# A change to a kernel

A Trainium2 kernel in raw Bass. Each change is traced through the code before it is run; then its result is given, and at the end why.

## The inputs

The reference program's inputs, by name, type and shape:

~~~text
L0_attn_x: float32 [32, 512, 256]
L0_attn_Wq: float32 [256, 256]
L0_attn_bq: float32 [256]
L0_attn_Wk: float32 [256, 256]
L0_attn_bk: float32 [256]
L0_attn_Wv: float32 [256, 256]
L0_attn_bv: float32 [256]
L0_attn_Wo: float32 [256, 256]
L0_attn_bo: float32 [256]
L0_ffn_router_w: float32 [8, 256]
L0_ffn_router_bias: float32 [8]
L0_ffn_sw1: float32 [256, 512]
L0_ffn_sw3: float32 [256, 512]
L0_ffn_sw2: float32 [512, 256]
L0_ffn_ew1: float32 [8, 256, 256]
L0_ffn_ew2: float32 [8, 256, 256]
~~~

## The kernel

This version passes the check below.

~~~python
import concourse.bass as bass
from concourse import mybir
from contextlib import ExitStack
F32 = mybir.dt.float32
F16 = mybir.dt.float16
U32 = mybir.dt.uint32
ACT = mybir.ActivationFunctionType
ALU = mybir.AluOpType
AX = mybir.AxisListType
NB, L, D = 32, 512, 256
H, DH = 16, 16
HS, HR, NE = 512, 256, 8
P = 128
NT = L // P
KT = D // P
MS = HS // P
MR = HR // P
EPS = 1e-5
WS = 64.0
SM = float(DH) ** -0.5
QK0 = 0
WV0 = QK0 + KT * 2 * D
WO0 = WV0 + KT * D
SA0 = WO0 + KT * D
SB0 = SA0 + KT * HS
SD0 = SB0 + KT * HS
EU0 = SD0 + MS * D
ED0 = EU0 + NE * KT * HR
RW0 = ED0 + NE * MR * D
WCOLS = RW0 + KT * NE
NCH = 7
CH = WCOLS // NCH
assert CH * NCH == WCOLS and CH <= 4 * L
NS = H * 2
NQ = 16
KR = 66
FIRST_HALF = (
    ["V0", "V1", "OT3", "D2", "AT0", "AT1", "D3", "WO0", "WO1", "LNO1", "D4", "D5", "LNO2", "D6", "D7", "LNC1",
     "D8", "D9", "LNC2", "D10", "D11", "XT0", "XT1"]
    + [f"D{n}" for n in range(12, 16)] + ["LNF1", "U0", "U1", "LNF2"] + [f"U{n}" for n in range(2, 14)]
    + ["LNA1", "U14", "MT", "U15", "LNA2"] + [f"S{n}" for n in range(2 * MS)]
)
BETWEEN = {1: ["XA0"], 2: ["XA1"], 3: ["RT"], 4: ["Q0"], 5: ["GATE"], 6: ["OT0"], 7: ["Q1"], 8: ["DS0"], 9: ["Q2"],
           10: ["OT1"], 11: ["DS1"], 12: ["Q3"], 13: ["D0"], 14: ["OT2"], 15: ["D1"]}
EARLY = ("DS0", "DS1", "D0", "D1")
SCORES_AT = "21101000110000000000000001110010122222212221000000000000"
def stage_of(item):
    if item[:2] in ("OT",):
        return "c" if item == "OT3" else "b"
    if item[0] == "V" or item == "MT":
        return "b"
    if item in EARLY:
        return "c"
    if item[0] == "D" or item[:3] == "LNF":
        return "d"
    if item[:2] == "XA" or item[0] == "Q" or item[:3] == "LNA":
        return "a"
    return "c"
SHIFT = {"a": 1, "b": 0, "c": -1, "d": -2}
USES_BANK = ("OT", "V", "DS", "AT", "D", "WO", "XT", "U", "S", "MT", "XA", "RT", "Q")
def uses_bank(item):
    return not item.startswith("LN") and item != "GATE"
def first_half():
    done = 0
    for n, item in enumerate(FIRST_HALF):
        upto = done + int(SCORES_AT[n])
        yield range(done, upto), item
        done = upto
    assert done == NS
class Step:
    def __init__(self, i, at, base, per):
        self.i, self.at, self.base, self.per = i, at, base, per
        self.has = {s: 0 <= at + SHIFT[s] < NB for s in SHIFT}
        self.plan, self.used = {}, [0, 0, 0]
        order = [x for _, x in first_half()] + [x for n in range(NQ) for x in BETWEEN.get(n, [])]
        n = 0
        for item in order:
            if uses_bank(item) and self.has[stage_of(item)]:
                self.plan[item] = (n % 3, self.used[n % 3])
                self.used[n % 3] += 1
                n += 1
    def count(self, stage, per, c):
        return self.i * per + (SHIFT[stage] * per + c)
    def first(self, stage):
        return self.at + SHIFT[stage] == 0
    def bank(self, item):
        return self.plan[item][0]
    def nth(self, item):
        bank, nth = self.plan[item]
        n = self.base[bank] + nth + 1
        return n if self.per is None else self.i * self.per[bank] + (n - self.at * self.per[bank])
    def refills(self, item):
        return self.base[self.plan[item][0]] + self.plan[item][1] > 0
def steps():
    base, out = [0, 0, 0], []
    for at in range(-1, NB + 2):
        s = Step(at, at, list(base), None)
        out.append(s)
        base = [b + u for b, u in zip(base, s.used)]
    return out
LOOP = (2, NB - 2)
def walk(eng, body):
    every = steps()
    for s in every:
        if s.at < LOOP[0] or s.at > LOOP[1]:
            body(s)
        elif s.at == LOOP[0]:
            with eng.Fori(LOOP[0], LOOP[1] + 1) as i:
                body(Step(i, s.at, s.base, list(s.used)))
def block_program(nc, x, wall, bqk, rows, tabs, iota, ident, zeros, out):
    ctx = ExitStack()
    with ctx:
        def sb(name, shape, dt):
            return ctx.enter_context(nc.sbuf_tensor(name, shape, dt))
        def sem(name):
            return ctx.enter_context(nc.semaphore(name))
        w_hi = sb("w_hi", [P, WCOLS], F16)
        w_lo = sb("w_lo", [P, WCOLS], F16)
        ident32 = sb("ident32", [P, P], F32)
        ident16 = sb("ident16", [P, P], F16)
        bqk_sb = sb("bqk_sb", [P, 4], F32)
        rows_sb = sb("rows_sb", [P, 2 * D + NE], F32)
        tabs_sb = sb("tabs_sb", [P, 2, L], F32)
        iota_sb = sb("iota_sb", [P, NE], F32)
        minus_half = sb("minus_half", [P, NT], F32)
        bv_b, bo_b, rb_b = rows_sb[:, 0:D], rows_sb[:, D:2 * D], rows_sb[:, 2 * D:]
        xin = sb("xin", [P, NT, D], F32)
        xnT_h = sb("xnT_h", [P, KT, L], F16)
        xnT_l = sb("xnT_l", [P, KT, L], F16)
        rope = sb("rope", [P, 2, L], F32)
        hid = rope
        rot_h = sb("rot_h", [P, 2, 2, L], F16)
        rot_l = sb("rot_l", [P, 2, 2, L], F16)
        qS = sb("qS", [P, H, L], F16)
        kS = sb("kS", [P, H, L], F16)
        vaug = sb("vaug", [P, NT, H, 32], F32)
        negm = sb("negm", [P, NT, H], F32)
        mcols = sb("mcols", [P, NT, 2 * H], F16)
        mrows = sb("mrows", [2 * H, L], F16)
        probs = sb("probs", [P, 2, 4, L], F32)
        oT = sb("oT", [P, 2, L], F32)
        recip = sb("recip", [P, 4, NT * 4], F32)
        tok = sb("tok", [P, NT, D], F32)
        cT_h = sb("cT_h", [P, KT, L], F16)
        cT_l = sb("cT_l", [P, KT, L], F16)
        x1 = sb("x1", [P, NT, D], F32)
        x1old = sb("x1old", [P, NT, D], F32)
        eh_h = sb("eh_h", [P, NE * MR, L], F16)
        eh_l = sb("eh_l", [P, NE * MR, L], F16)
        sh_h = sb("sh_h", [P, MS, L], F16)
        sh_l = sb("sh_l", [P, MS, L], F16)
        y = sb("y", [P, NT, D], F32)
        st6 = sb("st6", [P, 4, NT, 6], F32)
        mv = sb("mv", [P, 4, NT, 2], F32)
        veps = sb("veps", [P, 4, NT], F32)
        rstd = sb("rstd", [P, 4, NT], F32)
        negmean = sb("negmean", [P, 4, NT], F32)
        shift = sb("shift", [P, 4, NT], F32)
        carry = sb("carry", [P, 8], F32)
        gexp = sb("gexp", [P, NT, NE], F32)
        gs = sb("gs", [P, NT, NE], F32)
        gsel = sb("gsel", [P, NT, NE], F32)
        gtop = sb("gtop", [P, NT, NE], F32)
        gidx = sb("gidx", [P, NT, NE], U32)
        gidf = sb("gidf", [P, NT, 2], F32)
        gone = sb("gone", [P, 2, NT, NE], F32)
        gmask = sb("gmask", [P, NT, NE], F32)
        gss = sb("gss", [P, NT, NE], F32)
        gden = sb("gden", [P, 4, NT], F32)
        gtmp = sb("gtmp", [P, 2, NT, NE], F32)
        comb = sb("comb", [P, NT, NE], F32)
        psum = ctx.enter_context(nc.psum_tensor("psum", [P, 8 * L], F32))
        def pair(n):
            return psum[:, (n % 2) * 2 * L:(n % 2 + 1) * 2 * L]
        pv = psum[:, 4 * L:5 * L]
        def bank(n):
            return psum[:, (5 + n) * L:(6 + n) * L]
        w_loaded = [sem("w_loaded0"), sem("w_loaded1")]
        c_loaded = sem("c_loaded")
        c_made = sem("c_made")
        p_made = sem("p_made")
        w_hi_made = sem("w_hi_made")
        w_lo_made = sem("w_lo_made")
        x_loaded = sem("x_loaded")
        xres_loaded = sem("xres_loaded")
        x1_kept = sem("x1_kept")
        rep_done = [sem("rep_done0"), sem("rep_done1")]
        m_loaded = sem("m_loaded")
        stored = sem("stored")
        filled = [sem(f"filled{b}") for b in range(3)]
        emptied = [sem(f"emptied{b}") for b in range(3)]
        scores_full = sem("scores_full")
        scores_max = sem("scores_max")
        scoresT_full = sem("scoresT_full")
        exp_done = sem("exp_done")
        pv_done = sem("pv_done")
        oT_ready = sem("oT_ready")
        m_split = sem("m_split")
        xT_hi = sem("xT_hi")
        cT_hi = sem("cT_hi")
        rope_sum = sem("rope_sum")
        rope_hi = sem("rope_hi")
        rope_lo = sem("rope_lo")
        sh_hi = sem("sh_hi")
        h_lo = sem("h_lo")
        recip_ready = sem("recip_ready")
        ln_step = [sem(f"ln_step{k}") for k in "AOCF"]
        rstd_ready = [sem(f"rstd_ready{k}") for k in "AOCF"]
        applied = [sem(f"applied{k}") for k in "AOCF"]
        x1_ready = sem("x1_ready")
        y_ready = sem("y_ready")
        gate_step = sem("gate_step")
        A_, O_, C_, F_ = range(4)
        REP = 9 * 16
        NLN = 2 * NT + 2
        GST = 25
        block = ctx.enter_context(nc.Block())
        @block.sync
        def _(sp):
            for c in range(NCH):
                if c >= 2:
                    sp.wait_ge(w_lo_made, c - 1)
                sp.dma_start(probs[:, c % 2, :, :].rearrange("p a b -> p (a b)")[:, 0:CH],
                             wall[:, c * CH:(c + 1) * CH]).then_inc(w_loaded[c % 2], 16)
                if c == 1:
                    for dst, src in ((ident32[:, :], ident), (bqk_sb[:, :], bqk), (rows_sb[:, :], rows),
                                     (tabs_sb[:, :, :].rearrange("p a b -> p (a b)"), tabs), (iota_sb[:, :], iota)):
                        sp.dma_start(dst, src).then_inc(c_loaded, 16)
            def seq(ap, s, stage):
                n = s.i + SHIFT[stage]
                n = n if isinstance(n, int) else sp.snap(n)
                return ap[bass.ds(n, 1)].rearrange("o (p t) d -> p (o t) d", t=NT)
            def body(s):
                if s.has["a"]:
                    src = seq(x, s, "a")
                    if not s.first("a"):
                        sp.wait_ge(xT_hi, s.count("a", KT, 0))
                    sp.dma_start(xin[:, :, :], src).then_inc(x_loaded, 16)
                if s.has["d"]:
                    dst = seq(out, s, "d")
                    sp.wait_ge(y_ready, s.count("d", 1, 1))
                    sp.dma_start(dst, y[:, :, :]).then_inc(stored, 16)
                if s.has["c"]:
                    sp.wait_ge(applied[C_], s.count("c", NT, NT))
                    sp.dma_start(x1old[:, :, :], x1[:, :, :]).then_inc(x1_kept, 16)
                if s.has["b"]:
                    src = seq(x, s, "b")
                    if not s.first("b"):
                        sp.wait_ge(x1_kept, s.count("b", 16, 0))
                    sp.dma_start(x1[:, :, :], src).then_inc(xres_loaded, 16)
                    sp.wait_ge(emptied[s.bank("MT")], s.nth("MT"))
                    for r in range(2):
                        sp.dma_start(qS[64 + r:65 + r, :, :], mrows[H * r:H * (r + 1), :]).then_inc(m_loaded, 16)
                if s.has["a"]:
                    for half in range(2):
                        hs = slice(8 * half, 8 * half + 8)
                        if s.has["b"]:
                            sp.wait_ge(scoresT_full, s.count("b", 2 * NQ, NQ * (half + 1)))
                        sp.dma_start(qS[64:66, hs, :], zeros).then_inc(rep_done[half], 16)
                        sp.wait_ge(rope_lo, s.count("a", 4, 2 * half + 2))
                        for r in range(4):
                            sp.dma_start(qS[DH * r:DH * (r + 1), hs, :],
                                         (rot_h, rot_l, rot_h, rot_l)[r][:, 0, half, :]).then_inc(rep_done[half], 16)
                            sp.dma_start(kS[DH * r:DH * (r + 1), hs, :],
                                         (rot_h, rot_h, rot_l, rot_l)[r][:, 1, half, :]).then_inc(rep_done[half], 16)
            walk(sp, body)
            sp.wait_ge(stored, 16 * NB)
        @block.tensor
        def _(pe):
            mm = nc.tensor.matmul
            def three(dst, terms):
                n = 3 * len(terms)
                k = 0
                for lh, ll, rh, rl in terms:
                    for a, b in ((lh, rh), (lh, rl), (ll, rh)):
                        last = mm(dst, a, b, start=(k == 0), stop=(k == n - 1))
                        k += 1
                return last
            def claim(s, item):
                if s.refills(item):
                    pe.wait_ge(emptied[s.bank(item)], s.nth(item) - 1)
                return bank(s.bank(item)), filled[s.bank(item)]
            def features(s, item, w0, width, kts, xh, xl):
                dst, sig = claim(s, item)
                three(dst, [(w_hi[:, w0 + kt * width:w0 + kt * width + P], w_lo[:, w0 + kt * width:w0 + kt * width + P],
                             xh[:, kt, :], xl[:, kt, :]) for kt in range(kts)]).then_inc(sig, 1)
            def tokens(s, item, tp, w0, kts, xh, xl, k0=0):
                dst, sig = claim(s, item)
                for u in range(2):
                    t = 2 * tp + u
                    last = three(dst[:, u * D:(u + 1) * D],
                                 [(xh[:, k0 + k, t * P:(t + 1) * P], xl[:, k0 + k, t * P:(t + 1) * P],
                                   w_hi[:, w0 + k * D:w0 + (k + 1) * D], w_lo[:, w0 + k * D:w0 + (k + 1) * D])
                                  for k in range(kts)])
                last.then_inc(sig, 1)
            def turned(s, item, src):
                dst, sig = claim(s, item)
                for t in range(NT):
                    last = nc.tensor.transpose(dst[:, t * P:(t + 1) * P], src(t), ident32[:, :])
                last.then_inc(sig, 1)
            def scores(s, n):
                h = n // 2
                if n % 16 == 0:
                    pe.wait_ge(rep_done[n // 16], s.count("b", REP, REP))
                if n >= 2:
                    pe.wait_ge(scores_max, s.count("b", NS, n - 1))
                elif not s.first("b"):
                    pe.wait_ge(exp_done, s.count("b", NS, n - 1))
                for u in range(2):
                    q0 = (2 * (n % 2) + u) * P
                    last = mm(pair(n)[:, u * L:(u + 1) * L], qS[0:KR, h, q0:q0 + P], kS[0:KR, h, :],
                              start=True, stop=True)
                last.then_inc(scores_full, 1)
            def scoresT(s, n, p):
                g, kt = n // 4, n % 4
                m = 2 * n + p
                if m == 0:
                    pe.wait_ge(m_loaded, s.count("b", 32, 32))
                if m < 2:
                    pe.wait_ge(scores_max, s.count("b", NS, NS - 1 + m))
                else:
                    pe.wait_ge(exp_done, s.count("b", NS, m - 1))
                for u in range(2):
                    h = 4 * g + 2 * p + u
                    last = mm(pair(m)[:, u * L:(u + 1) * L], kS[0:KR, h, kt * P:(kt + 1) * P], qS[0:KR, h, :],
                              start=True, stop=True)
                last.then_inc(scoresT_full, 1)
            def weighted(s, n):
                g, kt = n // 4, n % 4
                if n == 0:
                    pe.wait_ge(emptied[s.bank("V1")], s.nth("V1"))
                if kt == 0 and not (g == 0 and s.first("b")):
                    pe.wait_ge(oT_ready, s.count("b", 4, g))
                pe.wait_ge(exp_done, s.count("b", NS, 2 * n + 2))
                for j in range(4):
                    last = mm(pv[32 * j:32 * j + 32, :], vaug[:, kt, 4 * g + j, :], probs[:, n % 2, j, :],
                              start=(kt == 0), stop=(kt == 3))
                last.then_inc(pv_done, 1)
            def item_pe(s, item):
                if item[:2] == "OT":
                    g = int(item[2:])
                    pe.wait_ge(oT_ready, s.count(stage_of(item), 4, g + 1))
                    turned(s, item, lambda t: oT[:, g % 2, t * P:(t + 1) * P])
                elif item[:2] == "AT":
                    kt = int(item[2:])
                    pe.wait_ge(emptied[s.bank("OT3")], s.nth("OT3"))
                    turned(s, item, lambda t: tok[:, t, kt * P:(kt + 1) * P])
                elif item[:2] == "XT":
                    kt = int(item[2:])
                    pe.wait_ge(applied[C_], s.count("c", NT, NT))
                    turned(s, item, lambda t: tok[:, t, kt * P:(kt + 1) * P])
                elif item[:2] == "XA":
                    kt = int(item[2:])
                    pe.wait_ge(applied[A_], s.count("a", NT, NT))
                    turned(s, item, lambda t: xin[:, t, kt * P:(kt + 1) * P])
                elif item[0] == "V":
                    tokens(s, item, int(item[1:]), WV0, KT, xnT_h, xnT_l)
                elif item[:2] == "WO":
                    for kt in range(KT):
                        pe.wait_ge(emptied[s.bank(f"AT{kt}")], s.nth(f"AT{kt}"))
                    tokens(s, item, int(item[2:]), WO0, KT, cT_h, cT_l)
                elif item[:2] == "DS":
                    pe.wait_ge(h_lo, s.count("c", NE * MR + MS, NE * MR + MS))
                    tokens(s, item, int(item[2:]), SD0, MS, sh_h, sh_l)
                elif item[0] == "D":
                    e, tp = divmod(int(item[1:]), 2)
                    tokens(s, item, tp, ED0 + e * MR * D, MR, eh_h, eh_l, MR * e)
                elif item[0] == "U":
                    e, m = divmod(int(item[1:]), MR)
                    if item == "U0":
                        for kt in range(KT):
                            pe.wait_ge(emptied[s.bank(f"XT{kt}")], s.nth(f"XT{kt}"))
                    features(s, item, EU0 + e * KT * HR + m * P, HR, KT, cT_h, cT_l)
                elif item[0] == "S":
                    m, ab = divmod(int(item[1:]), 2)
                    features(s, item, (SA0, SB0)[ab] + m * P, HS, KT, cT_h, cT_l)
                elif item[0] == "Q":
                    n = int(item[1:])
                    half, w = divmod(n, 2)
                    if n == 0:
                        for kt in range(KT):
                            pe.wait_ge(emptied[s.bank(f"XA{kt}")], s.nth(f"XA{kt}"))
                    features(s, item, QK0 + w * D + half * P, 2 * D, KT, xnT_h, xnT_l)
                elif item == "RT":
                    dst, sig = claim(s, item)
                    for t in range(NT):
                        ts = slice(t * P, (t + 1) * P)
                        k = 0
                        for kt in range(KT):
                            rw = slice(RW0 + kt * NE, RW0 + (kt + 1) * NE)
                            for a, b in ((cT_h, w_hi), (cT_h, w_lo), (cT_l, w_hi), (cT_l, w_lo)):
                                last = mm(dst[:, t * NE:(t + 1) * NE], a[:, kt, ts], b[:, rw],
                                          start=(k == 0), stop=(k == 4 * KT - 1))
                                k += 1
                    last.then_inc(sig, 1)
                elif item == "MT":
                    dst, sig = claim(s, item)
                    pe.wait_ge(m_split, s.count("b", 2, 2))
                    half = dst[:, 0:L // 2].bitcast(F16)
                    for t in range(NT):
                        last = nc.tensor.transpose(half[0:2 * H, t * P:(t + 1) * P], mcols[:, t, :], ident16[:, :])
                    last.then_inc(sig, 1)
            pe.wait_ge(c_made, 2)
            pe.wait_ge(p_made, 3)
            pe.wait_ge(w_lo_made, NCH)
            def body(s):
                for tiles, item in first_half():
                    if s.has["b"]:
                        for n in tiles:
                            scores(s, n)
                    if s.has[stage_of(item)]:
                        item_pe(s, item)
                for n in range(NQ):
                    if s.has["b"]:
                        for p in range(2):
                            scoresT(s, n, p)
                        if n >= 1:
                            weighted(s, n - 1)
                    for item in BETWEEN.get(n, []):
                        if s.has[stage_of(item)]:
                            item_pe(s, item)
                if s.has["b"]:
                    weighted(s, NQ - 1)
            walk(pe, body)
        @block.scalar
        def _(act):
            A = nc.scalar.activation
            def item_act(s, item):
                if item in ("LNO2", "LNC2", "LNF2"):
                    k = "AOCF".index(item[2])
                    dst, src = {"O": (tok, tok), "C": (tok, x1), "F": (y, y)}[item[2]]
                    act.wait_ge(rstd_ready[k], s.count(stage_of(item), 2, 2))
                    for t in range(NT):
                        A(dst[:, t, :], src[:, t, :], ACT.Identity, scale=rstd[:, k, t:t + 1],
                          bias=shift[:, k, t:t + 1]).then_inc(applied[k], 1)
                if item[:2] in ("AT", "XT", "XA"):
                    kt = int(item[2:])
                    act.wait_ge(filled[s.bank(item)], s.nth(item))
                    src = bank(s.bank(item))
                    if item[:2] == "XA":
                        if s.has["b"]:
                            act.wait_ge(emptied[s.bank("V1")], s.nth("V1"))
                        A(xnT_h[:, kt, :], src, ACT.Identity).then_inc(xT_hi, 1)
                    else:
                        if item[:2] == "XT":
                            act.wait_ge(emptied[s.bank("WO1")], s.nth("WO1"))
                        A(cT_h[:, kt, :], src, ACT.Identity).then_inc(cT_hi, 1)
                elif item[:2] == "DS":
                    tp = int(item[2:])
                    act.wait_ge(filled[s.bank(item)], s.nth(item))
                    src = bank(s.bank(item))
                    if not s.first("c"):
                        act.wait_ge(stored, s.count("c", 16, 0))
                    A(y[:, 2 * tp:2 * tp + 2, :].rearrange("p a b -> p (a b)"), src, ACT.Identity,
                      scale=1.0 / WS).then_inc(emptied[s.bank(item)], 1)
                elif item[0] == "U":
                    n = int(item[1:])
                    act.wait_ge(filled[s.bank(item)], s.nth(item))
                    src = bank(s.bank(item))
                    if n >= 2 or not s.first("c"):
                        act.wait_ge(h_lo, s.count("c", NE * MR + MS, n - 1))
                    if n == 0:
                        act.wait_ge(rope_lo, s.count("b", 4, 4) if s.has["b"] else 4 * NB)
                    A(hid[:, n % 2, :], src, ACT.Gelu, scale=1.0 / WS)
                    A(eh_h[:, n, :], src, ACT.Gelu, scale=1.0 / WS).then_inc(emptied[s.bank(item)], 1)
                elif item[0] == "S":
                    m, ab = divmod(int(item[1:]), 2)
                    if ab == 0:
                        act.wait_ge(filled[s.bank(item)], s.nth(item))
                        src = bank(s.bank(item))
                        act.wait_ge(h_lo, s.count("c", NE * MR + MS, NE * MR + m - 1))
                        A(hid[:, m % 2, :], src, ACT.Silu, scale=1.0 / WS).then_inc(emptied[s.bank(item)], 1)
                elif item == "RT":
                    act.wait_ge(filled[s.bank(item)], s.nth(item))
                    src = bank(s.bank(item))
                    if not s.first("c"):
                        act.wait_ge(gate_step, s.count("c", GST, 0))
                    A(gexp[:, :, :].rearrange("p a b -> p (a b)"), src[:, 0:NT * NE], ACT.Exp,
                      scale=-1.0 / WS).then_inc(emptied[s.bank(item)], 1)
            def exps(s, n, p):
                m = 2 * n + p
                act.wait_ge(scoresT_full, s.count("b", NS, m + 1))
                if p == 0 and (n >= 2 or not s.first("b")):
                    act.wait_ge(pv_done, s.count("b", NQ, n - 1))
                A(probs[:, n % 2, 2 * p:2 * p + 2, :].rearrange("p a b -> p (a b)"), pair(m), ACT.Exp,
                  scale=SM).then_inc(exp_done, 1)
            def group_out(s, g):
                act.wait_ge(pv_done, s.count("b", NQ, 4 * g + 4))
                if g >= 2:
                    act.wait_ge(emptied[s.bank(f"OT{g - 2}")], s.nth(f"OT{g - 2}"))
                elif g == 1 and s.has["c"]:
                    act.wait_ge(emptied[s.bank("OT3")], s.nth("OT3"))
                A(oT[:, g % 2, :], pv, ACT.Identity).then_inc(oT_ready, 1)
            for c in range(NCH):
                act.wait_ge(w_loaded[c % 2], 16 * (c // 2 + 1))
                A(w_hi[:, c * CH:(c + 1) * CH], probs[:, c % 2, :, :].rearrange("p a b -> p (a b)")[:, 0:CH],
                  ACT.Identity, scale=WS).then_inc(w_hi_made, 1)
            def body(s):
                for _, item in first_half():
                    if s.has[stage_of(item)]:
                        item_act(s, item)
                for n in range(NQ):
                    if s.has["b"]:
                        for p in range(2):
                            exps(s, n, p)
                        if n >= 4 and n % 4 == 0:
                            group_out(s, n // 4 - 1)
                    for item in BETWEEN.get(n, []):
                        if s.has[stage_of(item)]:
                            item_act(s, item)
                if s.has["b"]:
                    group_out(s, 3)
            walk(act, body)
        @block.gpsimd
        def _(pool):
            TT = nc.gpsimd.tensor_tensor
            def flat(a):
                return a[:, :, :].rearrange("p a b -> p (a b)")
            nc.gpsimd.memset(vaug[:, :, :, :], 1.0).then_inc(p_made, 1)
            pool.wait_ge(p_made, 1)
            nc.gpsimd.memset(kS[64:66, :, :], 1.0).then_inc(p_made, 1)
            pool.wait_ge(p_made, 2)
            nc.gpsimd.memset(minus_half[:, :], -0.5).then_inc(p_made, 1)
            pool.wait_ge(p_made, 3)
            def item_pool(s, item):
                if item[:2] == "LN" and item[3] == "1":
                    k = "AOCF".index(item[2])
                    pool.wait_ge(ln_step[k], s.count(stage_of(item), NLN, NLN))
                    TT(rstd[:, k, :], veps[:, k, :], minus_half[:, :], ALU.pow).then_inc(rstd_ready[k], 1)
                    pool.wait_ge(rstd_ready[k], s.count(stage_of(item), 2, 1))
                    TT(shift[:, k, :], negmean[:, k, :], rstd[:, k, :], ALU.mult).then_inc(rstd_ready[k], 1)
                elif item == "LNO2":
                    pool.wait_ge(applied[O_], s.count("c", NT, NT))
                    pool.wait_ge(xres_loaded, s.count("c", 16, 16))
                    TT(flat(x1), flat(x1), flat(tok), ALU.add).then_inc(x1_ready, 1)
                elif item == "LNF2":
                    pool.wait_ge(applied[F_], s.count("d", NT, NT))
                    pool.wait_ge(x1_kept, s.count("d", 16, 16))
                    TT(flat(y), flat(y), flat(x1old), ALU.add).then_inc(y_ready, 1)
                elif item[0] == "U":
                    n = int(item[1:])
                    pool.wait_ge(emptied[s.bank(item)], s.nth(item))
                    TT(eh_l[:, n, :], hid[:, n % 2, :], eh_h[:, n, :], ALU.subtract).then_inc(h_lo, 1)
                elif item[0] == "S" and int(item[1:]) % 2:
                    m = int(item[1:]) // 2
                    pool.wait_ge(sh_hi, s.count("c", MS, m + 1))
                    TT(sh_l[:, m, :], hid[:, m % 2, :], sh_h[:, m, :], ALU.subtract).then_inc(h_lo, 1)
            def body(s):
                for _, item in first_half():
                    if s.has[stage_of(item)]:
                        item_pool(s, item)
                for n in range(NQ):
                    for item in BETWEEN.get(n, []):
                        if s.has[stage_of(item)]:
                            item_pool(s, item)
            walk(pool, body)
        @block.vector
        def _(dve):
            V = nc.vector
            def norm_stats(s, k, src):
                st = "acc d".replace(" ", "")[k]
                c = lambda n: s.count(st, NLN, n)
                for t in range(NT):
                    V.bn_stats(st6[:, k, t, :], src[:, t, :]).then_inc(ln_step[k], 1)
                dve.wait_ge(ln_step[k], c(NT))
                V.memset(carry[:, k:k + 1], 0.0)
                for t in range(NT):
                    V.bn_aggr(mv[:, k, t, :], st6[:, k, t, :]).then_inc(ln_step[k], 1)
                dve.wait_ge(ln_step[k], c(2 * NT))
                V.tensor_scalar(negmean[:, k, :], mv[:, k, :, 0], -1.0, None, ALU.mult).then_inc(ln_step[k], 1)
                V.tensor_scalar(veps[:, k, :], mv[:, k, :, 1], EPS, None, ALU.add).then_inc(ln_step[k], 1)
            def norm_apply(s, k, dst, src):
                st = "accd"[k]
                dve.wait_ge(rstd_ready[k], s.count(st, 2, 2))
                for t in range(NT):
                    V.tensor_scalar(dst[:, t, :], src[:, t, :], mv[:, k, t, 0:1], rstd[:, k, t:t + 1],
                                    ALU.subtract, ALU.mult).then_inc(applied[k], 1)
            def gates(s):
                k = [0]
                def step(ins):
                    k[0] += 1
                    ins.then_inc(gate_step, 1)
                    dve.wait_ge(gate_step, s.count("c", GST, k[0]))
                flat = lambda a: a.rearrange("p a b -> p (a b)")
                step(V.tensor_scalar(flat(gss[:, :, :]), flat(gexp[:, :, :]), 1.0, None, ALU.add))
                step(V.reciprocal(flat(gs[:, :, :]), flat(gss[:, :, :])))
                k[0] += 1
                V.tensor_tensor(gsel[:, :, :], gs[:, :, :], rb_b.unsqueeze(1).broadcast_to([P, NT, NE]),
                                ALU.add).then_inc(gate_step, 1)
                dve.wait_ge(gate_step, s.count("c", GST, k[0]))
                V.memset(carry[:, 4:5], 0.0)
                for t in range(NT):
                    k[0] += 1
                    V.max(gtop[:, t, :], gsel[:, t, :]).then_inc(gate_step, 1)
                dve.wait_ge(gate_step, s.count("c", GST, k[0]))
                V.memset(carry[:, 5:6], 0.0)
                for t in range(NT):
                    k[0] += 1
                    V.max_index(gidx[:, t, :], gtop[:, t, :], gsel[:, t, :]).then_inc(gate_step, 1)
                dve.wait_ge(gate_step, s.count("c", GST, k[0]))
                step(V.tensor_copy(gidf[:, :, :], gidx[:, :, 0:2]))
                for c in range(2):
                    k[0] += 1
                    V.tensor_tensor(gone[:, c, :, :], iota_sb[:, :].unsqueeze(1).broadcast_to([P, NT, NE]),
                                    gidf[:, :, c:c + 1].broadcast_to([P, NT, NE]), ALU.is_equal).then_inc(gate_step, 1)
                dve.wait_ge(gate_step, s.count("c", GST, k[0]))
                step(V.tensor_tensor(gmask[:, :, :], gone[:, 0, :, :], gone[:, 1, :, :], ALU.add))
                step(V.tensor_tensor(gss[:, :, :], gmask[:, :, :], gs[:, :, :], ALU.mult))
                step(V.tensor_reduce(gden[:, 0, :], gss[:, :, :], axis=AX.X, op=ALU.add))
                step(V.tensor_scalar(gden[:, 1, :], gden[:, 0, :], 1e-9, 1.0 / WS, ALU.is_gt, ALU.mult))
                step(V.tensor_scalar(gden[:, 2, :], gden[:, 0, :], 1e-9, None, ALU.add))
                step(V.reciprocal(gden[:, 3, :], gden[:, 2, :]))
                step(V.tensor_tensor(gden[:, 3, :], gden[:, 3, :], gden[:, 1, :], ALU.mult))
                step(V.tensor_scalar(gden[:, 2, :], gden[:, 1, :], -0.5, 0.5 / WS, ALU.mult, ALU.add))
                for c, (a, b) in enumerate(((gss, 3), (gmask, 2))):
                    k[0] += 1
                    V.tensor_tensor(gtmp[:, c, :, :], a[:, :, :],
                                    gden[:, b, :].unsqueeze(2).broadcast_to([P, NT, NE]), ALU.mult).then_inc(gate_step, 1)
                dve.wait_ge(gate_step, s.count("c", GST, k[0]))
                step(V.tensor_tensor(comb[:, :, :], gtmp[:, 0, :, :], gtmp[:, 1, :, :], ALU.add))
                assert k[0] == GST, k[0]
            def item_dve(s, item):
                if uses_bank(item):
                    done = emptied[s.bank(item)]
                if item[:2] == "OT":
                    g = int(item[2:])
                    dve.wait_ge(filled[s.bank(item)], s.nth(item))
                    src = bank(s.bank(item))
                    if item == "OT0" and s.has["c"]:
                        dve.wait_ge(emptied[s.bank("XT1")], s.nth("XT1"))
                    stage = stage_of(item)
                    v = src.rearrange("p (a c) -> p a c", c=32)
                    V.reciprocal(recip[:, g, :], v[:, :, DH]).then_inc(recip_ready, 1)
                    dve.wait_ge(recip_ready, s.count(stage, 4, g + 1))
                    V.tensor_tensor(tok[:, :, 64 * g:64 * g + 64].rearrange("p t (j c) -> p t j c", c=DH),
                                    src.rearrange("p (t j c) -> p t j c", t=NT, c=32)[:, :, :, 0:DH],
                                    recip[:, g, :].rearrange("p (t j) -> p t j", t=NT).unsqueeze(3)
                                    .broadcast_to([P, NT, 4, DH]), ALU.mult).then_inc(done, 1)
                elif item[:2] in ("AT", "XT", "XA"):
                    kt = int(item[2:])
                    dve.wait_ge(filled[s.bank(item)], s.nth(item))
                    src = bank(s.bank(item))
                    if item[:2] == "XA":
                        dve.wait_ge(xT_hi, s.count("a", KT, kt + 1))
                        V.tensor_tensor(xnT_l[:, kt, :], src, xnT_h[:, kt, :], ALU.subtract).then_inc(done, 1)
                    else:
                        dve.wait_ge(cT_hi, s.count("c", 2 * KT, kt + 1 + (KT if item[:2] == "XT" else 0)))
                        V.tensor_tensor(cT_l[:, kt, :], src, cT_h[:, kt, :], ALU.subtract).then_inc(done, 1)
                elif item[0] == "V":
                    tp = int(item[1:])
                    dve.wait_ge(filled[s.bank(item)], s.nth(item))
                    src = bank(s.bank(item))
                    if tp == 0 and not s.first("b"):
                        dve.wait_ge(oT_ready, s.count("b", 4, 0))
                    for u in range(2):
                        last = V.scalar_tensor_tensor(vaug[:, 2 * tp + u, :, 0:DH],
                                                      src[:, u * D:(u + 1) * D].rearrange("p (h c) -> p h c", c=DH),
                                                      1.0 / WS, bv_b.rearrange("p (h c) -> p h c", c=DH),
                                                      ALU.mult, ALU.add)
                    last.then_inc(done, 1)
                elif item[:2] == "WO":
                    tp = int(item[2:])
                    dve.wait_ge(filled[s.bank(item)], s.nth(item))
                    src = bank(s.bank(item))
                    for u in range(2):
                        last = V.scalar_tensor_tensor(tok[:, 2 * tp + u, :], src[:, u * D:(u + 1) * D], 1.0 / WS, bo_b,
                                                      ALU.mult, ALU.add)
                    last.then_inc(done, 1)
                elif item == "LNO1":
                    for tp in range(2):
                        dve.wait_ge(emptied[s.bank(f"WO{tp}")], s.nth(f"WO{tp}"))
                    norm_stats(s, O_, tok)
                elif item == "LNC1":
                    dve.wait_ge(x1_ready, s.count("c", 1, 1))
                    norm_stats(s, C_, x1)
                elif item[:2] == "DS":
                    pass
                elif item[0] == "D":
                    n = int(item[1:])
                    e, tp = divmod(n, 2)
                    dve.wait_ge(filled[s.bank(item)], s.nth(item))
                    src = bank(s.bank(item))
                    so_far = f"D{n - 2}" if n >= 2 else f"DS{tp}"
                    if so_far not in EARLY or item in EARLY:
                        dve.wait_ge(emptied[s.bank(so_far)], s.nth(so_far))
                    for u in range(2):
                        t = 2 * tp + u
                        last = V.scalar_tensor_tensor(y[:, t, :], src[:, u * D:(u + 1) * D], comb[:, t, e:e + 1],
                                                      y[:, t, :], ALU.mult, ALU.add)
                    last.then_inc(done, 1)
                elif item == "LNF1":
                    for n in (14, 15):
                        dve.wait_ge(emptied[s.bank(f"D{n}")], s.nth(f"D{n}"))
                    norm_stats(s, F_, y)
                elif item == "LNA1":
                    dve.wait_ge(x_loaded, s.count("a", 16, 16))
                    norm_stats(s, A_, xin)
                elif item == "LNA2":
                    norm_apply(s, A_, xin, xin)
                elif item[0] == "S" and int(item[1:]) % 2:
                    m = int(item[1:]) // 2
                    dve.wait_ge(filled[s.bank(item)], s.nth(item))
                    src = bank(s.bank(item))
                    dve.wait_ge(emptied[s.bank(f"S{2 * m}")], s.nth(f"S{2 * m}"))
                    V.scalar_tensor_tensor(hid[:, m % 2, :], hid[:, m % 2, :], 1.0 / WS, src, ALU.mult,
                                           ALU.mult).then_inc(done, 1)
                    dve.wait_ge(emptied[s.bank(item)], s.nth(item))
                    V.tensor_copy(sh_h[:, m, :], hid[:, m % 2, :]).then_inc(sh_hi, 1)
                elif item[0] == "Q":
                    n = int(item[1:])
                    half, w = divmod(n, 2)
                    dve.wait_ge(filled[s.bank(item)], s.nth(item))
                    src = bank(s.bank(item))
                    if n == 0 and s.has["c"]:
                        dve.wait_ge(h_lo, s.count("c", NE * MR + MS, NE * MR + MS))
                    if n > 0 or not s.first("a"):
                        dve.wait_ge(rope_lo, s.count("a", 4, n))
                    b = slice(2 * w + half, 2 * w + half + 1)
                    V.scalar_tensor_tensor(rope[:, 0, :], src, bqk_sb[:, b], tabs_sb[:, 0, :], ALU.add, ALU.mult)
                    for to, of in ((0, P // 2), (P // 2, 0)):
                        last = V.scalar_tensor_tensor(rope[to:to + P // 2, 1, :], src[of:of + P // 2, :],
                                                      bqk_sb[of:of + P // 2, b], tabs_sb[of:of + P // 2, 1, :],
                                                      ALU.add, ALU.mult)
                    last.then_inc(done, 1)
                    dve.wait_ge(emptied[s.bank(item)], s.nth(item))
                    V.tensor_tensor(rope[:, 0, :], rope[:, 0, :], rope[:, 1, :], ALU.add).then_inc(rope_sum, 1)
                    dve.wait_ge(rope_sum, s.count("a", 4, n + 1))
                    if n == 0 and not s.first("a"):
                        for r in range(2):
                            dve.wait_ge(rep_done[r], s.count("a", REP, 0))
                    V.tensor_copy(rot_h[:, w, half, :], rope[:, 0, :]).then_inc(rope_hi, 1)
                    dve.wait_ge(rope_hi, s.count("a", 4, n + 1))
                    V.tensor_tensor(rot_l[:, w, half, :], rope[:, 0, :], rot_h[:, w, half, :],
                                    ALU.subtract).then_inc(rope_lo, 1)
                elif item == "GATE":
                    dve.wait_ge(emptied[s.bank("RT")], s.nth("RT"))
                    gates(s)
                elif item == "MT":
                    dve.wait_ge(scores_max, s.count("b", NS, NS))
                    V.tensor_copy(mcols[:, :, 0:H], negm[:, :, :]).then_inc(m_split, 1)
                    dve.wait_ge(m_split, s.count("b", 2, 1))
                    V.tensor_tensor(mcols[:, :, H:2 * H], negm[:, :, :], mcols[:, :, 0:H],
                                    ALU.subtract).then_inc(m_split, 1)
                    dve.wait_ge(filled[s.bank(item)], s.nth(item))
                    src = bank(s.bank(item))
                    if not s.first("b"):
                        dve.wait_ge(m_loaded, s.count("b", 32, 0))
                    V.tensor_copy(mrows[:, :], src[:, 0:L // 2].bitcast(F16)[0:2 * H, :]).then_inc(done, 1)
            def maxima(s, n):
                h, qp = divmod(n, 2)
                dve.wait_ge(scores_full, s.count("b", NS, n + 1))
                if n == 0 and not s.first("b"):
                    dve.wait_ge(m_split, s.count("b", 2, 0))
                V.tensor_reduce(negm[:, 2 * qp:2 * qp + 2, h], pair(n).rearrange("p (a b) -> p a b", b=L), axis=AX.X,
                                op=ALU.max, negate=True).then_inc(scores_max, 1)
            dve.wait_ge(c_loaded, 16 * 5)
            V.tensor_copy(ident16[:, :], ident32[:, :]).then_inc(c_made, 1)
            V.tensor_scalar(bqk_sb[:, :], bqk_sb[:, :], WS, None, ALU.mult).then_inc(c_made, 1)
            dve.wait_ge(c_made, 2)
            dve.wait_ge(p_made, 3)
            for c in range(NCH):
                dve.wait_ge(w_hi_made, c + 1)
                cols = slice(c * CH, (c + 1) * CH)
                V.scalar_tensor_tensor(w_lo[:, cols], probs[:, c % 2, :, :].rearrange("p a b -> p (a b)")[:, 0:CH],
                                       WS, w_hi[:, cols], ALU.mult, ALU.subtract).then_inc(w_lo_made, 1)
            def body(s):
                for tiles, item in first_half():
                    if s.has["b"]:
                        for n in tiles:
                            maxima(s, n)
                    if s.has[stage_of(item)]:
                        item_dve(s, item)
                for n in range(NQ):
                    for item in BETWEEN.get(n, []):
                        if s.has[stage_of(item)]:
                            item_dve(s, item)
            walk(dve, body)
_PARAMS = ["x", "wall", "bqk", "rows", "tabs", "iota", "ident", "zeros"]
def kernel(L0_attn_x, L0_attn_Wq, L0_attn_bq, L0_attn_Wk, L0_attn_bk, L0_attn_Wv, L0_attn_bv, L0_attn_Wo, L0_attn_bo,
           L0_ffn_router_w, L0_ffn_router_bias, L0_ffn_sw1, L0_ffn_sw3, L0_ffn_sw2, L0_ffn_ew1, L0_ffn_ew2):
    import numpy as np
    import concourse.bacc as bacc
    from concourse import mybir as mb
    from concourse.bass_utils import run_bass_kernel_spmd
    a = np.asarray
    order = np.array([[[(8 * hf + hh) * DH + j for hh in range(8)] for j in range(DH)] for hf in range(2)]).ravel()
    def rows_on_partitions(w):
        return w.reshape(-1, P, w.shape[-1]).transpose(1, 0, 2).reshape(P, -1)
    qT, kT = a(L0_attn_Wq).T, a(L0_attn_Wk).T
    wqk = np.concatenate([qT[:, order], kT[:, order]], axis=1)
    parts = [wqk, a(L0_attn_Wv).T, a(L0_attn_Wo).T, a(L0_ffn_sw1), a(L0_ffn_sw3), a(L0_ffn_sw2)]
    parts += [a(L0_ffn_ew1)[e] for e in range(NE)] + [a(L0_ffn_ew2)[e] for e in range(NE)] + [a(L0_ffn_router_w).T]
    wall = np.concatenate([rows_on_partitions(w) for w in parts], axis=1)
    bq, bk = a(L0_attn_bq), a(L0_attn_bk)
    bqk = np.stack([b[order].reshape(2, P)[hf] for b in (bq, bk) for hf in range(2)], axis=1)
    rows = np.concatenate([np.broadcast_to(a(r)[None, :], (P, a(r).shape[0]))
                           for r in (L0_attn_bv, L0_attn_bo, L0_ffn_router_bias)], axis=1)
    inv = (np.float32(1.0) / np.power(np.float32(10000.0), np.arange(0, DH, 2, dtype=np.float32) / np.float32(DH)))
    pos = np.array([NT * p + t for t in range(NT) for p in range(P)], np.float32)
    ang = (pos[None, :] * inv[:, None].astype(np.float32)).astype(np.float64)
    j = np.arange(P) // 8
    sign = np.where(j < DH // 2, 1.0, -1.0)[:, None]
    tabs = np.concatenate([np.cos(ang)[j % 8] / WS, sign * np.sin(ang)[j % 8] / WS], axis=1).astype(np.float32)
    iota = np.broadcast_to(np.arange(NE, dtype=np.float32)[None, :], (P, NE))
    ident = np.eye(P, dtype=np.float32)
    zeros = np.zeros((2, 8 * L), np.float16)
    arrays = dict(x=a(L0_attn_x), wall=wall, bqk=bqk, rows=rows, tabs=tabs, iota=iota, ident=ident, zeros=zeros)
    arrays = {k: np.ascontiguousarray(v) for k, v in arrays.items()}
    nc = bacc.Bacc("TRN2", target_bir_lowering=False, num_devices=1)
    args = [nc.dram_tensor(f"{k}_dram", arrays[k].shape, mb.dt.from_np(arrays[k].dtype), kind="ExternalInput").ap()
            for k in _PARAMS]
    args.append(nc.dram_tensor("out_dram", (NB, L, D), mb.dt.float32, kind="ExternalOutput").ap())
    block_program(nc, *args)
    r = run_bass_kernel_spmd(nc, [{f"{k}_dram": v for k, v in arrays.items()}], core_ids=[0])
    return r.results[0]["out_dram"]
~~~

## The check

Each version is built for the chip and then run in the instruction-level simulator with its race detector on. The run must end, and the outputs must be finite and agree with the reference within bounds. A version can fail by a data race, a semaphore race, a deadlock, NaN or inf, wrong values, a read of memory that it has not written, or a refusal by the build. The simulator fills memory that was never written with NaN and refuses most reads of bytes that still belong to an earlier tile.

## Change 1, to the kernel above

~~~diff
--- before.py
+++ after.py
@@ -35,15 +35,15 @@
 NQ = 16
 KR = 66
 FIRST_HALF = (
-    ["V0", "V1", "OT3", "D2", "AT0", "AT1", "D3", "WO0", "WO1", "LNO1", "D4", "D5", "LNO2", "D6", "D7", "LNC1",
-     "D8", "D9", "LNC2", "D10", "D11", "XT0", "XT1"]
-    + [f"D{n}" for n in range(12, 16)] + ["LNF1", "U0", "U1", "LNF2"] + [f"U{n}" for n in range(2, 14)]
-    + ["LNA1", "U14", "MT", "U15", "LNA2"] + [f"S{n}" for n in range(2 * MS)]
+    ["V0", "V1", "OT3", "D2", "D3", "AT0", "AT1", "D4", "D5", "WO0", "WO1", "D6", "LNO1", "LNO2", "D7", "D8", "D9",
+     "D10", "LNC1", "LNC2", "D11", "D12", "XT0", "XT1", "D13", "D14", "D15", "RT", "LNF1", "U0", "U1", "LNF2"]
+    + [f"U{n}" for n in range(2, 15)]
+    + ["LNA1", "U15", "S0", "S1", "MT", "S2", "LNA2", "S3"] + [f"S{n}" for n in range(4, 2 * MS)]
 )
-BETWEEN = {1: ["XA0"], 2: ["XA1"], 3: ["RT"], 4: ["Q0"], 5: ["GATE"], 6: ["OT0"], 7: ["Q1"], 8: ["DS0"], 9: ["Q2"],
-           10: ["OT1"], 11: ["DS1"], 12: ["Q3"], 13: ["D0"], 14: ["OT2"], 15: ["D1"]}
+BETWEEN = {0: ["XA0", "XA1"], 3: ["Q0"], 4: ["GATE"], 5: ["DS0"], 6: ["OT0"], 7: ["Q1"], 8: ["DS1"], 9: ["Q2"],
+           10: ["OT1"], 11: ["D0"], 12: ["Q3"], 13: ["D1"], 14: ["OT2"]}
 EARLY = ("DS0", "DS1", "D0", "D1")
-SCORES_AT = "21101000110000000000000001110010122222212221000000000000"
+SCORES_AT = "211011000101100000000000000100010222221222220000000000000"
 def stage_of(item):
     if item[:2] in ("OT",):
         return "c" if item == "OT3" else "b"
@@ -367,9 +367,6 @@
                     tokens(s, item, tp, ED0 + e * MR * D, MR, eh_h, eh_l, MR * e)
                 elif item[0] == "U":
                     e, m = divmod(int(item[1:]), MR)
-                    if item == "U0":
-                        for kt in range(KT):
-                            pe.wait_ge(emptied[s.bank(f"XT{kt}")], s.nth(f"XT{kt}"))
                     features(s, item, EU0 + e * KT * HR + m * P, HR, KT, cT_h, cT_l)
                 elif item[0] == "S":
                     m, ab = divmod(int(item[1:]), 2)
@@ -382,6 +379,8 @@
                             pe.wait_ge(emptied[s.bank(f"XA{kt}")], s.nth(f"XA{kt}"))
                     features(s, item, QK0 + w * D + half * P, 2 * D, KT, xnT_h, xnT_l)
                 elif item == "RT":
+                    for kt in range(KT):
+                        pe.wait_ge(emptied[s.bank(f"XT{kt}")], s.nth(f"XT{kt}"))
                     dst, sig = claim(s, item)
                     for t in range(NT):
                         ts = slice(t * P, (t + 1) * P)
@@ -402,8 +401,11 @@
                     last.then_inc(sig, 1)
             pe.wait_ge(c_made, 2)
             pe.wait_ge(p_made, 3)
-            pe.wait_ge(w_lo_made, NCH)
+            pe.wait_ge(w_lo_made, 1)
+            assert WV0 <= CH
             def body(s):
+                if s.at == 0:
+                    pe.wait_ge(w_lo_made, NCH)
                 for tiles, item in first_half():
                     if s.has["b"]:
                         for n in tiles:
@@ -444,6 +446,8 @@
                     else:
                         if item[:2] == "XT":
                             act.wait_ge(emptied[s.bank("WO1")], s.nth("WO1"))
+                        elif not s.first("c"):
+                            act.wait_ge(h_lo, s.count("c", NE * MR + MS, 0))
                         A(cT_h[:, kt, :], src, ACT.Identity).then_inc(cT_hi, 1)
                 elif item[:2] == "DS":
                     tp = int(item[2:])
~~~

### Trace

1. Hunks, in order.
 - `FIRST_HALF`: D items move among AT, WO and LNO; LNO1/LNO2 and LNC1/LNC2 become adjacent; `RT` enters before `LNF1`; `MT` and `LNA2` move among the S items. This touches `plan`, banks 0–2, `filled` and `emptied`.
 - `BETWEEN`: XA0 and XA1 go to slot 0, Q0 to 3, GATE to 4, DS0 to 5, DS1 to 8, D0 to 11, D1 to 13. `RT` leaves.
 - `SCORES_AT`: a new distribution of scores and maxima.
 - PE U0 loses its wait on `emptied` of XT0/XT1; PE RT gains it (`cT_h`, `cT_l`).
 - PE prologue: `w_lo_made` is awaited at 1, then at NCH when `s.at == 0`; an assert on `WV0` is added.
 - ACT AT items gain `act.wait_ge(h_lo, s.count("c", NE * MR + MS, 0))` after the first sequence.

2. Does the table fit? The list has 17 + 15 entries up to `LNF2`, then U2–U14 (13), eight up to S3, and S4–S7: 57. The string reads 13 characters summing to 9, 14 zeros, then 1,000,1,0, five 2s, a 1, five 2s and 13 zeros: 57 characters, sum 9+1+1+10+1+10 = 32 = `NS`. The last scores fall at index 43 (U13); MT is at 49, so `scores_max` can reach `NS` before MT. `assert done == NS` holds.

3. Bank accounting. `plan` is built from `first_half()` and then BETWEEN in slot order, and PE issues in that order. A full step has 49 + 13 = 62 bank items, as before the change. Steps 2–30 have all four stages, so the linear `nth` is exact. Each use waits for the previous emptying of its bank, so increments of one `emptied` semaphore by ACT and by DVE are serial. No two increments can meet one wait.

4. Weights. WCOLS = 1024+512+512+1024+1024+1024+4096+4096+16 = 13328, so CH = 1904 and `WV0` = 1024: the assert holds. At step −1 only stage a exists: XA uses `ident32` (`c_loaded` before `c_made`), and Q reads columns below 1024. `w_lo_made` ≥ 1 follows DVE's wait on `w_hi_made` ≥ 1, so both halves of chunk 0 are complete. V0 first appears at step 0, after `pe.wait_ge(w_lo_made, NCH)`. Later chunks are written to disjoint columns.

5. Can U0 read `cT` too early? RT (index 27) and U0 (29) are both stage c, and RT runs first on PE. RT waits for `emptied` of XT0 and XT1, which DVE raises after writing `cT_l`, itself after `cT_hi`. U0 inherits this through PE's queue; its missing wait is covered.

6. Can AT overwrite `cT` while old readers remain? The count is 20(i−1). At step 2 it is 20: 16 U and 4 S from step 1. Pool's last increments follow `sh_hi`, which follows `filled` of S7, so PE has read everything; RT precedes U on PE and ACT itself awaited its `filled`. DVE's `cT_l` write waits for `cT_hi`. At step 1 `s.first("c")` skips the wait, with no earlier readers. Pool's increments come from the previous step's first half, so no cycle arises. XT still waits for `emptied` of WO1.

7. RT and the gate. ACT writes `gexp` earlier now; `gate_step` ≥ 25(i−1) means the previous GATE is complete. GATE, slot 4, waits for `emptied` of RT. Its new `comb` follows D15 of the older sequence on DVE, and LNF1 waited for D14 and D15. D0 at slot 11 follows the last `step`, which waits for `comb`. Slots 4 and 11 are in order.

8. y. DS0 on ACT waits for `stored` 16(i−1), the older output. D0 and D1 wait for `emptied` of DS0 and DS1. D2 has no wait on D0 (`so_far not in EARLY or item in EARLY` is false), so what orders the read of `y`? In steps with OT3, DVE waits for OT3's `recip_ready`, an increment queued after D0 and D1. The kernel already takes a last increment as covering earlier DVE work, and the Trainium skill's PSUM page calls that queue strict FIFO. Step 33 has no OT3: step 32 has 50 items, D0 is number 48 (bank 0) and D1 is 49 (bank 1). In step 33 D2 claims bank 0 and D3 bank 1, so their `filled` follows D0's and D1's emptying.

9. Expert buffers. DS0 on PE waits for `h_lo` of all 20, and D0, D1 and next step's D2–D15 follow it. U0 overwrites `eh_h` only after `filled` of U0, issued after D15 on PE; the Trainium skill's TensorE page states that matmuls complete in program order.

10. XA at slot 0. PE waits for `applied[A_]`, raised at LNA2 (index 51). ACT's `xnT_h` write waits for `emptied` of V1, so V0 and V1 have read; old Q reads precede those on PE. `xnT_l` follows `xT_hi`. ACT does exps(0,0) and exps(0,1), then XA0 and XA1; PE's scoresT(0,·) precede them too, so no circular wait. Q0 waits for both XA emptyings. Its `rope` write still waits for full `h_lo`, since `hid` aliases it, and step at+1's U0 waits for `rope_lo`.

11. LN chains. LNO1 stats (DVE), Pool `rstd`, ACT LNO2, Pool add to `x1`, DVE LNC1 on `x1_ready`, then LNC2: each wait points to an item earlier in the shared order. PE's XT wait needs LNC2; DVE before LNC1 needs only D10 or earlier, which PE issues before XT0. `tok` passes OT, AT, WO, LNO2, LNC2, XT under unchanged waits; OT0 waits for XT1.

12. S, MT, LNA2. S0 waits for `h_lo` 15 relative, U14's `hid[0]`; S2 waits for 16, U15's `hid[1]`. Pool runs LNA1 before U15 and needs only DVE's stats. MT claims U15's bank, emptied by ACT; S3 claims S1's bank, which DVE empties before MT. LNA2 has its Pool inputs from LNA1. The m_loaded chain then runs through SP, which has passed `y_ready` and `x1_kept` by then.

13. Output groups. OT0 at 6, OT1 at 10 and OT2 at 14 follow group_out at 4, 8 and 12. Claims in BETWEEN reach three items back: DS0 to XA0, D0 to DS1, D1 to OT1, all earlier on every engine. No deadlock is found.

14. Forecast: a pass. The riskiest new access is RT and U0 reading `cT` in the first half, with AT rewriting it a step later; RT's `emptied` waits on XT0 and XT1 and the new `h_lo` wait close it. What remains is the chance of an untraced interleaving, most likely a race.

Verdict before the run: it passes the check (chance of passing: 87 in 100).

### Result

The version passed the check.

## Why change 1 passed

A near version failed with a data race:

~~~text
RaceCondition: Single-core race (core 0)
WRITE(cT_h) without proper synchronization with prior op READ(cT_h) which is PE instruction #386, but this WRITE is only synchronized with PE instructions through #378.
Prior Instruction I-778 :  PE Matmult out=[dt.float32@psum_set+2560:[[4096, 128], [1, 8]]] in=[dt.float16@w_lo_set+13312:[[13328, 128], [1, 8]], dt.float16@cT_h_set:[[1024, 128], [1, 128]]] start_tensor_calc=False stop_tensor_calc=False tile_size=(128, 128) tile_position=(0, 0) 
[cut]
~~~

From that version to this one:

~~~diff
--- before.py
+++ after.py
@@ -368,7 +368,4 @@
                 elif item[0] == "U":
                     e, m = divmod(int(item[1:]), MR)
-                    if item == "U0":
-                        for kt in range(KT):
-                            pe.wait_ge(emptied[s.bank(f"XT{kt}")], s.nth(f"XT{kt}"))
                     features(s, item, EU0 + e * KT * HR + m * P, HR, KT, cT_h, cT_l)
                 elif item[0] == "S":
@@ -383,4 +380,6 @@
                     features(s, item, QK0 + w * D + half * P, 2 * D, KT, xnT_h, xnT_l)
                 elif item == "RT":
+                    for kt in range(KT):
+                        pe.wait_ge(emptied[s.bank(f"XT{kt}")], s.nth(f"XT{kt}"))
                     dst, sig = claim(s, item)
                     for t in range(NT):
~~~

The riskiest place is RT, moved ahead of U0 to directly follow the XT and D items. It reads `cT_h` and `cT_l`, which ACT and DVE rewrite for XT0 and XT1. The lines that order it are RT's `pe.wait_ge(emptied[s.bank(f"XT{kt}")], s.nth(f"XT{kt}"))`. DVE raises that increment after writing `cT_l`, itself after `cT_hi`. U0 follows RT on PE, so its removed wait is covered.

The near version differs only in that these lines stood at U0, behind RT. Its message names an RT matmult: `w_lo` at column 13312 = `RW0`, reading `cT_h`, output at 2560 = 5·512, bank 0.

Step 1 explains it. Stage d is absent there, so the bank order is V0, V1, OT3, AT0, AT1, WO0, WO1, XT0, XT1, RT. RT is n = 9, bank 0, and claims only behind WO1; nothing waits for XT's writes. In a full step D14 and D15 reuse XT0's and XT1's banks, and their claims would order RT; there RT is n = 23, bank 2, which the message's address rules out. The message is cut before the writer, but the writer is ACT's XT0 copy: the read covers `cT_h` columns 0 to 127, which lie in the kt = 0 part that XT0 writes and XT1 does not. Counting one PE instruction per matmul or transpose, #378 is XT0's last transpose in step 1, whose `filled` ACT awaits, and #386 is RT's second matmul there.

The rule, that a wait must order reader and writer, comes from the code and the message.

On a chip. No chip run of this version is shown, and a pass in the simulator leaves that open.

The trace in hindsight. Step 5 decided it: "RT waits for `emptied` of XT0 and XT1" and U0 inherits that through PE's queue; step 14 named the same access as the riskiest. The recount agrees: 57 items, 32 scores, 62 bank items, WCOLS 13328, RT at index 27, D0 and D1 at numbers 48 and 49 in step 32. Step 5 did not say that the wait is indispensable only where the D claims are missing, in step 1. The pass settles, for the simulator, the open remark in step 14 about an untraced interleaving; step 8's reliance on a queued increment covering D0 and D1 is settled there only.

To carry over. When a reader is moved ahead of the item that held its wait, check that the wait moves with it, and test the first steps, where skipped stages remove bank claims that order the reader in full steps.
